# A change to a kernel

A Trainium2 kernel in raw Bass. Each change is traced through the code before it is run; then its result is given, and at the end why.

## The inputs

From the reference program:

~~~python
kernel_name = 'mk_seq_postln_d2_jaxref_r4_2c34e3'
~~~

The reference program's inputs, by name, type and shape:

~~~text
L0_attn_X: float32 [4, 1024, 256]
L0_attn_W_Q: float32 [8, 256, 32]
L0_attn_W_K: float32 [8, 256, 32]
L0_attn_W_V: float32 [8, 256, 32]
L0_attn_W_G: float32 [256, 256]
L0_attn_W_O: float32 [256, 256]
L0_attn_gn_weight: float32 [256]
L0_attn_gn_bias: float32 [256]
L0_ffn_w1_w: float32 [1024, 256]
L0_ffn_w1_s: float32 [1024]
L0_ffn_w2_w: float32 [1024, 256]
L0_ffn_w2_s: float32 [1024]
L0_ffn_h1_w: float32 [1024, 1024]
L0_ffn_h1_s: float32 [1024]
L0_ffn_h2_w: float32 [1024, 1024]
L0_ffn_h2_s: float32 [1024]
L0_ffn_w3_w: float32 [256, 1024]
L0_ffn_w3_s: float32 [256]
L1_attn_W_k: float32 [256, 256]
L1_attn_W_v: float32 [256, 256]
L1_attn_W_q: float32 [256, 256]
L1_ffn_W_r: float32 [256, 256]
L1_ffn_W_k: float32 [256, 256]
L1_ffn_W_v: float32 [256, 256]
L1_ffn_mu_r: float32 [256]
L1_ffn_mu_k: float32 [256]
~~~

## The kernel

This version passes the check below. Parts that the changes do not touch are left out, as marked.

~~~python
from contextlib import ExitStack
import concourse.bass as bass
from concourse import mybir
F32 = mybir.dt.float32
F32R = mybir.dt.float32r
I32 = mybir.dt.int32
ALU = mybir.AluOpType
ACT = mybir.ActivationFunctionType
AX_X = mybir.AxisListType.X
P = 128
BATCH, LENGTH, DIM = 4, 1024, 256
HEADS, HEAD = 8, 32
GROUPS, PER_GROUP = 2, 4
# ... lines 14 to 30 left out
class Steps:
    def __init__(self, eng, sem, per_chunk):
        self.eng, self.sem, self.per_chunk = eng, sem, per_chunk
    def begin(self, c):
        self.c, self.k = c, 0
    def done(self, ins):
        ins.then_inc(self.sem, 1)
        self.k += 1
# ... lines 39 to 42 left out
def build(nc, xT_d, x_d, rope_d, causal_d, ident_d, decay_d, wa_d, wo_d, gnw_d, gnb_d,
# ... lines 44 to 46 left out
    def sb(ctx, name, shape, dtype=F32):
        return ctx.enter_context(nc.sbuf_tensor(name, shape, dtype))
    def sem(ctx, name):
        return ctx.enter_context(nc.semaphore(name))
    with top:
        bank = [top.enter_context(nc.psum_tensor(f"bank{n}", [P, 512], F32)) for n in range(8)]
        ident = sb(top, "ident", [P, P])
        inv_pow = sb(top, "inv_pow", [P, 2 * HEADS])
# ... lines 55 to 82 left out
        def row_stats(steps, r, rows):
            for b in rows:
                ins = nc.vector.bn_stats(out=stats[:, b, :], in_=r[:, b, :])
            steps.done(ins)
        def layernorm(dve, steps, r, mv, rstd, ve_ready, rstd_ready, c, done_sem, meanwhile=None,
                      have_stats=False):
            if not have_stats:
                steps.wait()
                row_stats(steps, r, range(BATCH))
            steps.wait()
            nc.vector.tensor_tensor(mv[:, :, 0], stats[:, :, 1], stats[:, :, 4], ALU.add)
            nc.vector.tensor_tensor(spread[:], stats[:, :, 1], stats[:, :, 4], ALU.subtract)
            steps.done(nc.vector.tensor_tensor(mv[:, :, 1], stats[:, :, 2], stats[:, :, 5], ALU.add))
            steps.wait()
            nc.vector.tensor_scalar(mv[:, :, 0], mv[:, :, 0], 0.5, None, ALU.mult)
            nc.vector.tensor_tensor(spread[:], spread[:], spread[:], ALU.mult)
            steps.done(nc.vector.tensor_scalar(mv[:, :, 1], mv[:, :, 1], 1.0 / DIM, EPS, ALU.mult, ALU.add))
            steps.wait()
            nc.vector.scalar_tensor_tensor(out=mv[:, :, 1], in0=spread[:], scalar=0.25, in1=mv[:, :, 1],
                                           op0=ALU.mult, op1=ALU.add).then_inc(ve_ready, 1)
# ... lines 103 to 109 left out
        def moments(steps, r, mv, ve_ready):
            steps.wait()
            row_stats(steps, r, range(BATCH))
            steps.wait()
            nc.vector.tensor_tensor(mv[:, :, 0], stats[:, :, 1], stats[:, :, 4], ALU.add)
            nc.vector.tensor_tensor(spread[:], stats[:, :, 1], stats[:, :, 4], ALU.subtract)
            steps.done(nc.vector.tensor_tensor(mv[:, :, 1], stats[:, :, 2], stats[:, :, 5], ALU.add))
            steps.wait()
            nc.vector.tensor_scalar(mv[:, :, 0], mv[:, :, 0], -0.5, None, ALU.mult)
            nc.vector.tensor_tensor(spread[:], spread[:], spread[:], ALU.mult)
            steps.done(nc.vector.tensor_scalar(mv[:, :, 1], mv[:, :, 1], 1.0 / DIM, EPS, ALU.mult, ALU.add))
            steps.wait()
            nc.vector.scalar_tensor_tensor(out=mv[:, :, 1], in0=spread[:], scalar=0.25, in1=mv[:, :, 1],
                                           op0=ALU.mult, op1=ALU.add).then_inc(ve_ready, 1)
        def inverse_root(steps, x, y, z):
            steps.wait()
            steps.done(nc.vector.tensor_scalar(y.bitcast(I32), x.bitcast(I32), 1, None, ALU.arith_shift_right))
            steps.wait()
            steps.done(nc.vector.tensor_scalar(y.bitcast(I32), y.bitcast(I32), -1, 0x5F3759DF, ALU.mult, ALU.add))
            for _ in range(3):
                steps.wait()
                steps.done(nc.vector.tensor_tensor(z, y, y, ALU.mult))
                steps.wait()
                steps.done(nc.vector.scalar_tensor_tensor(out=z, in0=z, scalar=-0.5, in1=x,
                                                          op0=ALU.mult, op1=ALU.mult))
                steps.wait()
                steps.done(nc.vector.scalar_tensor_tensor(out=y, in0=z, scalar=1.5, in1=y,
                                                          op0=ALU.add, op1=ALU.mult))
# ... lines 138 to 141 left out
        with ExitStack() as ctx:
# ... lines 143 to 146 left out
            decay = sb(ctx, "decay", [P, GROUPS, P])
# ... lines 148 to 151 left out
            qk = sb(ctx, "qk", [P, 2, BATCH, 2 * DIM])
            turned = sb(ctx, "turned", [P, 2 * DIM])
            qkT = sb(ctx, "qkT", [P, 2, BATCH, 4, P])
            v = sb(ctx, "v", [P, 2, BATCH, DIM])
            gate = sb(ctx, "gate", [P, 2, BATCH, DIM])
            gate_b = sb(ctx, "gate_b", [P, BATCH, DIM])
            v_mean = sb(ctx, "v_mean", [P, KD, HEADS])
            probs = sb(ctx, "probs", [P, 2, PER_GROUP, 2, GROUPS, P])
# ... lines 160 to 166 stand in the diff
            r1 = (sb(ctx, "r1", [P, BATCH, DIM]), y4)
            look = sb(ctx, "look", [P, PIECE])
            mv1 = sb(ctx, "mv1", [P, BATCH, 2])
            rstd1 = sb(ctx, "rstd1", [P, BATCH])
            shift1 = sb(ctx, "shift1", [P, BATCH])
            const_in = sem(ctx, "const_in")
# ... lines 173 to 177 left out
            v_done = sem(ctx, "v_done")
            gate_done = sem(ctx, "gate_done")
            wv_mean = sem(ctx, "wv_mean")
            wv_done = sem(ctx, "wv_done")
            gw_done = sem(ctx, "gw_done")
            rope_done = sem(ctx, "rope_done")
            turn_done = sem(ctx, "turn_done")
            t_done = sem(ctx, "t_done")
# ... lines 186 to 191 stand in the diff
            var_done = sem(ctx, "var_done")
            rgn_done = sem(ctx, "rgn_done")
            sum_done = sem(ctx, "sum_done")
            state_done = sem(ctx, "state_done")
            ysq_done = sem(ctx, "ysq_done")
            z_done = sem(ctx, "z_done")
# ... lines 198 to 200 left out
            r1_done = sem(ctx, "r1_done")
# ... lines 202 to 218 left out
            def banks_of(n, b):
                return bank[2 * b:2 * b + 2] if isinstance(n, int) and n == 0 else bank[0:2]
# ... lines 221 to 231 left out
            def _(sp):
# ... lines 233 to 246 left out
                sp.dma_start(ident[:], ident_d).then_inc(const_in, 16)
# ... lines 248 to 251 left out
                sp.dma_start(gnw[:], gnw_d.broadcast_to([P, DIM])).then_inc(const_in, 16)
                sp.dma_start(gnb[:], gnb_d.broadcast_to([P, DIM])).then_inc(const_in, 16)
# ... lines 254 to 263 left out
                def body(c, parity, more_x):
# ... lines 265 to 269 left out
                    if not (isinstance(c, int) and c < 2):
                        store(c - 2, parity)
                    if not (isinstance(c, int) and c == 0):
                        sp.wait_ge(r1_done, c * 2)
# ... lines 274 to 281 left out
                for dst, col in ((w1r, COL_W1), (w2r, COL_W2), (w3r, COL_W3)):
                    n = dst.shape[1] * dst.shape[2]
                    sp.dma_start(dst[:].bitcast(F32).rearrange("p k n -> p (k n)"),
                                 ffn_s[:, col:col + n]).then_inc(w123_in, 16)
# ... lines 286 to 288 left out
                sp.dma_start(s3[:], s3_d.broadcast_to([P, DIM])).then_inc(ffn_in, 16)
# ... lines 290 to 299 left out
            def _(pe):
                def project(n, parity, b):
                    if b == 0:
                        pe.wait_ge(xT_in[parity], loaded(n, parity))
                    if not (isinstance(n, int) and n == 0):
                        pe.wait_ge(rope_done, n * BATCH + b)
                        pe.wait_ge(v_done, n * BATCH + b)
                        pe.wait_ge(gate_done, n * BATCH + b)
                    for half in range(2):
                        if isinstance(n, int) and n == 0 and b == 0:
# ... lines 310 to 318 left out
                def turn(n, parity, b):
                    pe.wait_ge(rope_done, n * BATCH + b + 1)
                    if not (isinstance(n, int) and n == 0):
                        pe.wait_ge(probs_done, n * 8)
                    elif b == 0:
                        pe.wait_ge(v_done, BATCH)
                        pe.wait_ge(gate_done, BATCH)
                        pe.wait_ge(rope_done, BATCH)
                    for t in range(4):
                        ins = nc.tensor.transpose(bank[4 + b][:, t * P:t * P + P],
                                                  qk[:, parity, b, t * P:t * P + P], ident[:])
                    ins.then_inc(t_done, 1)
                def scores(c, parity, r):
                    if r == 0:
                        pe.wait_ge(qkT_done, c * BATCH + BATCH)
                    else:
                        pe.wait_ge(probs_done, c * 8 + 4)
                    for b2 in range(2):
                        for g in range(GROUPS):
                            for j in range(PER_GROUP):
                                rows = slice(HEAD * j, HEAD * j + HEAD)
                                col = (b2 * GROUPS + g) * P
                                ins = nc.tensor.matmul(bank[4 + j][:, col:col + P],
# ... lines 342 to 376 stand in the diff
                                                      z[:, b, k * P:k * P + P], ident[:])
                        ins.then_inc(zt_ps, 1)
                def out_product(c):
                    pe.wait_ge(zT_done, c * 2 + 2)
                    for b in range(BATCH):
                        for k in range(KD):
                            ins = nc.tensor.matmul(bank[2 + b // 2][:, (b % 2) * DIM:(b % 2) * DIM + DIM],
# ... lines 384 to 386 left out
                            ins.then_inc(wo_ps, 1)
                def body(c, parity, follow, attend, more, more2):
                    n, other = c + 1, 1 - parity
                    if attend:
                        scores(c, parity, 0)
                    if more:
# ... lines 393 to 400 stand in the diff
                        turn_z(c - 1, attend)
                    if more:
                        project(n, other, 3)
                    if follow:
                        out_product(c - 1)
                    if more:
# ... lines 407 to 417 stand in the diff
                pe.wait_ge(const_in, 16 * N_CONST)
                for b in range(BATCH):
                    turn(0, 0, b)
                schedule1(pe, body)
            @block.scalar
            def _(act):
                def value_gate(n, parity, b):
                    act.wait_ge(proj_done, n * BATCH + b + 1)
                    pb = banks_of(n, b)[1]
                    nc.scalar.copy(v[:, parity, b, :], pb[:, 0:DIM]).then_inc(v_done, 1)
# ... lines 428 to 442 stand in the diff
                        ins = nc.scalar.activation(r1[parity][:, b, :], r1[parity][:, b, :], ACT.Identity,
                                                   scale=rstd1[:, b:b + 1], bias=shift1[:, b:b + 1])
                    ins.then_inc(ln1_done, 1)
                def z_out(c):
                    for k in range(KD):
                        act.wait_ge(zt_ps, c * 2 + k + 1)
                        nc.scalar.copy(zT[:, k, :], bank[2 + k][:]).then_inc(zT_done, 1)
                def turned_out(n, parity, b):
                    act.wait_ge(t_done, n * BATCH + b + 1)
                    nc.scalar.copy(qkT[:, parity, b, :, :], bank[4 + b][:].rearrange("p (t n) -> p t n", t=4)
# ... lines 453 to 455 left out
                def add_low_bits(c):
                    act.wait_ge(low_bits, c + 1)
                    nc.scalar.activation(look[:], look[:].bitcast(I32), ACT.Copy,
                                         accum_out=low_sum[:, bass.ds(c, 1)]).then_inc(low_added, 1)
                def body(c, parity, follow, attend, more, more2):
                    n, other = c + 1, 1 - parity
# ... lines 462 to 469 stand in the diff
                        value_gate(n, other, 2)
                    if follow:
                        z_out(c - 1)
                    if more:
                        value_gate(n, other, 3)
# ... lines 475 to 485 stand in the diff
                            look_load(c + 1)
                    else:
                        normalise(c - 1, other)
                for b in range(BATCH):
                    value_gate(0, 0, b)
                look_load(0)
# ... lines 492 to 496 left out
            def _(pool):
                nc.gpsimd.memset(inv_pow[:], -0.5).then_inc(pow_ready, 1)
                for b in range(BATCH):
                    nc.gpsimd.memset(state[:, b, :, :], 0.0).then_inc(state_done, 1)
                pool.wait_ge(pow_ready, 1)
                pool.wait_ge(state_done, BATCH)
                pool.wait_ge(const_in, 16 * N_CONST)
                def gate_norm(c, parity, h):
                    rows = slice(2 * h, 2 * h + 2)
                    pool.wait_ge(gate_done, c * BATCH + 2 * h + 2)
                    if not (isinstance(c, int) and c == 0):
                        pool.wait_ge(z_done, (c - 1) * 2 + h + 1)
                    nc.gpsimd.tensor_tensor(gate_b[:, rows], gate[:, parity, rows],
                                            gnb[:].unsqueeze(1).broadcast_to([P, 2, DIM]), ALU.mult).then_inc(gw_done, 1)
                    pool.wait_ge(gw_done, c * 4 + 2 * h + 1)
                    nc.gpsimd.tensor_tensor(gate[:, parity, rows], gate[:, parity, rows],
# ... lines 513 to 521 stand in the diff
                def group_root(c, h):
                    rows = slice(2 * h, 2 * h + 2)
                    pool.wait_ge(var_done, c * 2 + h + 1)
                    nc.gpsimd.tensor_tensor(rgn[:, rows].rearrange("p b h -> p (b h)"),
                                            var[:, rows].rearrange("p b h -> p (b h)"),
                                            inv_pow[:, 0:2 * HEADS], ALU.pow).then_inc(rgn_done, 1)
                def root(c):
                    pool.wait_ge(ve1, c + 1)
                    if not (isinstance(c, int) and c == 0):
# ... lines 531 to 534 left out
                def body(c, parity, follow, attend, more, more2):
                    if attend:
                        gate_norm(c, parity, 0)
                    if follow:
                        group_root(c - 1, 1)
                    if attend:
# ... lines 541 to 548 left out
                    if follow:
                        root(c - 1)
                    if attend:
# ... lines 552 to 555 left out
            def _(dve):
                norms = [Steps(dve, gn_steps[h], N_GN) for h in range(2)]
                ln1 = Steps(dve, ln1_steps, N_LN1)
                def centre_values(k):
                    w = wa[:, k, 2 * DIM:3 * DIM].rearrange("p (h e) -> p h e", e=HEAD)
                    nc.vector.tensor_reduce(v_mean[:, k, :], w, AX_X, ALU.add).then_inc(wv_mean, 1)
                    dve.wait_ge(wv_mean, k + 1)
                    nc.vector.scalar_tensor_tensor(out=w, in0=v_mean[:, k, :].unsqueeze(2).broadcast_to([P, HEADS, HEAD]),
                                                   scalar=-1.0 / HEAD, in1=w, op0=ALU.mult,
                                                   op1=ALU.add).then_inc(wv_done, 1)
                def rotate(n, parity, b):
# ... lines 567 to 569 left out
                    pb = banks_of(n, b)
                    raw = pb[0][:].rearrange("p (e two) -> p e two", two=2)
                    sin = rope[:, parity, 1, :].rearrange("p (e two) -> p e two", two=2)
                    tur = turned[:].rearrange("p (e two) -> p e two", two=2)
                    q = qk[:, parity, b, :]
                    nc.vector.tensor_tensor(q, pb[0][:], rope[:, parity, 0, :], ALU.mult)
                    if not (isinstance(n, int) and n == 0 and b == 0):
# ... lines 577 to 580 left out
                    nc.vector.tensor_tensor(q, q, turned[:], ALU.add).then_inc(rope_done, 1)
                def masked(c, r):
                    dve.wait_ge(scores_done, c * 2 + r + 1)
                    for j in range(PER_GROUP):
                        nc.vector.tensor_tensor(
                            probs[:, r, j, :, :, :].rearrange("p b g n -> p (b g) n"),
                            bank[4 + j][:].rearrange("p (x n) -> p x n", n=P),
# ... lines 588 to 594 stand in the diff
                    dve.wait_ge(var_sum, c * 2 + h + 1)
                    nc.vector.tensor_scalar(vflat, vflat, 1.0 / HEAD, EPS, ALU.mult, ALU.add).then_inc(var_done, 1)
                def gated(c, parity, h):
                    steps = norms[h]
# ... lines 599 to 618 stand in the diff
                    if not (isinstance(c, int) and c < 2):
                        dve.wait_ge(x1_out[parity], (c - parity) * 8)
                    for n in range(2):
                        dve.wait_ge(wo_ps, c * 2 + n + 1)
                        nc.vector.tensor_tensor(r1[parity][:, 2 * n:2 * n + 2, :],
                                                bank[2 + n][:].rearrange("p (b d) -> p b d", b=2),
                                                xtok[:, parity, 2 * n:2 * n + 2, :], ALU.add).then_inc(r1_done, 1)
                def norm_stats(c, parity):
                    ln1.begin(c)
                    dve.wait_ge(r1_done, c * 2 + 2)
                    if not (isinstance(c, int) and c == 0):
# ... lines 630 to 632 left out
                    nc.vector.tensor_tensor(mv1[:, :, 0], stats[:, :, 1], stats[:, :, 4], ALU.add)
                    nc.vector.tensor_tensor(spread[:], stats[:, :, 1], stats[:, :, 4], ALU.subtract)
                    ln1.done(nc.vector.tensor_tensor(mv1[:, :, 1], stats[:, :, 2], stats[:, :, 5], ALU.add))
# ... lines 636 to 638 left out
                    ln1.done(nc.vector.tensor_scalar(mv1[:, :, 1], mv1[:, :, 1], 1.0 / DIM, EPS, ALU.mult, ALU.add))
                    ln1.wait()
                    nc.vector.scalar_tensor_tensor(out=mv1[:, :, 1], in0=spread[:], scalar=0.25, in1=mv1[:, :, 1],
                                                   op0=ALU.mult, op1=ALU.add).then_inc(ve1, 1)
# ... lines 643 to 647 left out
                def body(c, parity, follow, attend, more, more2):
                    n, other = c + 1, 1 - parity
                    if attend:
                        masked(c, 0)
                    if follow:
# ... lines 653 to 655 left out
                    if follow:
                        gated(c - 1, other, 1)
                    if attend:
                        masked(c, 1)
                        spread_of(c, 0)
                    else:
                        dve.wait_ge(low_added, CHUNKS)
                        nc.vector.tensor_reduce(low_all[:], low_sum[:], AX_X, ALU.add).then_inc(low_done, 1)
# ... lines 664 to 667 left out
                    if attend:
# ... lines 669 to 671 left out
                    if follow:
                        residual(c - 1, other)
                        norm_stats(c - 1, other)
                    if attend:
# ... lines 676 to 728 left out
        with ExitStack() as ctx:
# ... lines 730 to 758 left out
            def bank_of(n):
                return bank[(n if n < KH else n + 2) % 4]
# ... lines 761 to 770 left out
            def along_j(x):
                return x.unsqueeze(2).broadcast_to([P, HALF, BS, BS])
            def along_i(x):
                return x.unsqueeze(3).broadcast_to([P, HALF, BS, BS])
# ... lines 775 to 823 left out
            def tensor_program(pe, narrow_w):
# ... lines 825 to 831 left out
                def weight(col, k, n, a, z):
                    return t["ffn"][:, col + k * n + a:col + k * n + z]
                def transposes(src, lo, ps):
                    for k in range(KD):
                        for b in range(BATCH):
                            ins = nc.tensor.transpose(bank[lo + k][:, b * P:b * P + P], src[:, b, k * P:k * P + P],
                                                      ident[:])
# ... lines 839 to 842 left out
                def product(out, pairs, first=True, last=True):
                    for n, (a, b) in enumerate(pairs):
                        ins = nc.tensor.matmul(out, a, b, start=(first and n == 0), stop=(last and n == len(pairs) - 1))
                    return ins
                def up(c, tiles, first=False):
                    if tiles[0] == 0:
# ... lines 849 to 851 left out
                    for m in tiles:
# ... lines 853 to 855 left out
                        elif m == 1 and not (isinstance(c, int) and c < 3):
                            pe.wait_ge(gated4, (c - 2) * 2)
                        elif m == 5 and not first:
                            pe.wait_ge(scaled_done, c * 2)
                        elif m == 2 and not (isinstance(c, int) and c == 0):
# ... lines 861 to 864 left out
                        cols = slice(m * P, m * P + P)
                        for n in range(2):
# ... lines 867 to 872 left out
                            ins = product(bank[pair(m) + n][:], pairs)
# ... lines 874 to 904 left out
                def down(c):
# ... lines 906 to 910 left out
                    for b in range(BATCH):
                        rows = slice(b * P, b * P + P)
                        out = bank[b // 2][:, (b % 2) * DIM:(b % 2) * DIM + DIM]
                        if narrow_w:
                            pairs = [(x[:, k, rows], w3r[:, k, :]) for k in range(KH) for x in (t["a_hi"], t["a_lo"])]
# ... lines 916 to 919 left out
                        else:
                            ins = product(out, [(t["a"][:, k, rows], weight(COL_W3, k, DIM, 0, DIM)) for k in range(KH)])
                        if b % 2:
                            ins.then_inc(w3_ps, 1)
                def scan_inputs(c, ffn):
                    pe.wait_ge(x2T_done, c * 2 + 2)
                    for b in range(BATCH):
# ... lines 927 to 929 left out
                        elif b == 3:
                            pe.wait_ge(kvq_done, c * 2 * BATCH + 4)
                        for n, (a, z) in enumerate(((0, 512), (512, 768))):
                            ins = product(bank[lo + n][:, 0:z - a],
                                          [(wide_b[:, k, b * P:b * P + P], wkvq[:, k, a:z]) for k in range(KD)])
                        ins.then_inc(kvq_ps, 1)
                def by_row(src, w, lo, ps):
                    for b in range(BATCH):
                        ins = product(bank[lo + b // 2][:, (b % 2) * DIM:(b % 2) * DIM + DIM],
# ... lines 939 to 941 left out
                def mix_in(c):
                    pe.wait_ge(mixk_done, c * 2 + 2)
                    for m in range(KD):
                        product(bank[4 + m][:], [(wk[:, k, m * P:m * P + P], wide_a[:, k, :]) for k in range(KD)]
# ... lines 946 to 948 left out
                def body(i, ffn, scan, mix, more):
                    c, d = i - 1, i - 2
                    if ffn:
                        up(i, range(2, KH - 1), first=not scan)
# ... lines 953 to 957 left out
                    if ffn:
                        up(i, [KH - 1])
# ... lines 960 to 982 left out
                    if ffn:
                        hidden(i, 1, 2)
                        if more:
                            if mix:
                                pe.wait_ge(sig_done, d * 2 + 2)
                            elif scan:
# ... lines 989 to 992 left out
                        if more:
                            up(i + 1, range(2))
                        down(i)
                x1_transposed(0)
                up(0, range(2))
                schedule(pe, body)
            def scalar_program(act, narrow_w):
# ... lines 1000 to 1004 left out
                def evacuate(dst, lo, c, ps, done):
                    for k in range(KD):
                        act.wait_ge(ps, c * 2 + k + 1)
                        nc.scalar.copy(dst[:, k, :], bank[lo + k][:]).then_inc(done, 1)
# ... lines 1009 to 1012 left out
                def product_hi(c, m):
                    act.wait_ge(prod_done, c * KH + m + 1)
                    nc.scalar.copy(t["a_hi"][:, m, :], t["whole"][:, m % 4, :]).then_inc(hi_done, 1)
# ... lines 1016 to 1027 left out
                def body(i, ffn, scan, mix, more):
                    c, d = i - 1, i - 2
                    started = isinstance(i, int) and i == 0
                    if mix and not ffn:
                        scan_tanh(d, BATCH - 1, 1)
                    if ffn:
                        for m in range(KH):
# ... lines 1035 to 1048 left out
                            nc.scalar.activation(dst, bank[pair(m)][:], ACT.Silu, scale=s1[:, m:m + 1]
# ... lines 1050 to 1058 left out
                    elif scan:
                        evacuate(wide_b, 6, c, x2T_ps, x2T_done)
                    def silu_tanh():
# ... lines 1062 to 1065 left out
                        nc.scalar.activation(tmp[:, HALF:NB, :, :].rearrange("p n i j -> p (n i j)"),
                                             t["Sq"][:].rearrange("p b d -> p (b d)"), ACT.Square
                                             ).then_inc(sq_tanh, 1)
                    def kvq_out(b):
# ... lines 1070 to 1073 left out
                        nc.scalar.copy(kvq[:, b, 0:512], bank[lo][:]).then_inc(kvq_done, 1)
                        nc.scalar.copy(kvq[:, b, 512:768], bank[lo + 1][:, 0:DIM]).then_inc(kvq_done, 1)
# ... lines 1076 to 1079 left out
                    def normalise(r, rstd, shift, ready, done):
# ... lines 1081 to 1084 left out
                        ins.then_inc(done, 1)
                    def mix_parts():
                        nc.scalar.copy(x3T[:, :, :, 0], x3T[:, :, :, P]).then_inc(x3T_col, 1)
                        act.wait_ge(x3T_col, d + 1)
                        for k in range(KD):
                            act.wait_ge(x3T_ps, d * 2 + k + 1)
                            nc.scalar.copy(x3T[:, k, :, 1:P + 1], bank[4 + k][:].rearrange("p (b n) -> p b n", b=BATCH)
                                           ).then_inc(x3T_done, 1)
                        act.wait_ge(x3T_done, d * 2 + 2)
                        if not (isinstance(i, int) and i == 2):
# ... lines 1095 to 1104 left out
                    if scan:
# ... lines 1106 to 1110 left out
                        nc.scalar.activation(tmp[:, 0:HALF, :, :].rearrange("p n i j -> p (n i j)").rearrange(
                            "p (b d) -> p b d", b=BATCH), kvq[:, :, 0:DIM], ACT.Square).then_inc(ksq_done, 1)
                    for n in range(2 * KH):
# ... lines 1114 to 1119 left out
                        if n == 2:
                            if mix:
                                mix_parts()
                            if scan:
                                nc.scalar.copy(t["x2res"][:], x2[:]).then_inc(x2_kept, 1)
# ... lines 1125 to 1131 left out
                        if n == KH - 1:
                            if mix:
                                act.wait_ge(dk_ps, d * 2 + 2)
                                for k in range(KD):
                                    nc.scalar.activation(wide_a[:, k, :], bank[4 + k][:], ACT.Relu).then_inc(relu_done, 1)
                                act.wait_ge(relu_done, d * 2 + 2)
                                for k in range(KD):
                                    nc.scalar.activation(wide_a[:, k, :], wide_a[:, k, :], ACT.Square).then_inc(kact_done, 1)
                                if isinstance(i, int) and i == 2:
# ... lines 1141 to 1143 left out
                                for r in range(2):
                                    act.wait_ge(dr_ps, d * 2 + r + 1)
                                    nc.scalar.activation(y4[:, 2 * r:2 * r + 2, :],
                                                         bank[6 + r][:].rearrange("p (b d) -> p b d", b=2),
# ... lines 1148 to 1154 left out
            def gpsimd_program(pool, narrow_w):
                t = tn if narrow_w else tw
                def root(dst, src, n, expo, ready, done, c):
                    pool.wait_ge(ready, c + 1)
                    nc.gpsimd.tensor_tensor(dst, src, expo[:, 0:n], ALU.pow).then_inc(done, 1)
                def root_and_shift(n, ready, rooted, done, c):
# ... lines 1161 to 1164 left out
                    nc.gpsimd.tensor_tensor(shift[:], rstd[:], mv[:, :, 0], ALU.mult).then_inc(done, 1)
                def help_step(c, s):
                    for hf in range(2):
                        q, st = half_blocks(t, s, hf)[2:4]
# ... lines 1169 to 1173 left out
                        nc.gpsimd.tensor_tensor(sq, st, along_j(q), ALU.mult).then_inc(readq_done, 1)
# ... lines 1175 to 1181 left out
                def body(i, ffn, scan, mix, more):
# ... lines 1183 to 1194 left out
                    last = isinstance(i, int) and i == CHUNKS
# ... lines 1196 to 1206 left out
            def vector_program(dve, narrow_w):
# ... lines 1208 to 1211 left out
                nc.vector.tensor_scalar(nu_r[:], mu_r[:], -1.0, 1.0, ALU.mult, ALU.add).then_inc(prep, 1)
                nc.vector.tensor_scalar(nu_k[:], mu_k[:], -1.0, 1.0, ALU.mult, ALU.add).then_inc(prep, 1)
                for k in range(KD):
                    for col in (0, P):
                        nc.vector.memset(x3T[:, k, :, col], 0.0).then_inc(prep, 1)
# ... lines 1217 to 1250 left out
                def parts(s, hf):
                    k, v, q, st, _ = half_blocks(t, s, hf)
# ... lines 1253 to 1257 left out
                def read_out(c, s, hf, steps):
                    k, v, q, st, w = parts(s, hf)
                    dve.wait_ge(post_tanh, c * 8 + 2 * s + hf + 1)
                    steps.done(nc.vector.tensor_tensor(w, st, along_j(q), ALU.mult))
                    steps.wait()
                    nc.vector.tensor_reduce(Sq[:, s, hf * HALF * BS:(hf + 1) * HALF * BS].rearrange(
                        "p (n i) -> p n i", i=BS), w, AX_X, ALU.add).then_inc(sq_done, 1)
                def update(c, s, hf):
                    k, v, q, st, w = parts(s, hf)
# ... lines 1267 to 1276 left out
                    nc.vector.tensor_tensor(st, st, w, ALU.add).then_inc(pre_tanh, 1)
# ... lines 1278 to 1281 left out
                def last_step(c, s):
                    for hf in range(2):
                        k, v, q, st, dl = half_blocks(t, s + 1, hf)
# ... lines 1285 to 1291 left out
                    for hf in range(2):
# ... lines 1293 to 1295 left out
                        nc.vector.tensor_tensor(st, st, outer, ALU.add).then_inc(pre_tanh, 1)
                        nc.vector.tensor_reduce(Sq[:, s, hf * HALF * BS:(hf + 1) * HALF * BS].rearrange(
                            "p (n i) -> p n i", i=BS), sq, AX_X, ALU.add).then_inc(sq_done, 1)
# ... lines 1299 to 1317 left out
                def mix_inputs(d, n, dst, mu, done):
                    for k in range(KD):
                        dve.wait_ge(part_done, d * 4 + 2 * n + k + 1)
                        w = dst[:, k, :].rearrange("p (b n) -> p b n", b=BATCH)
                        nc.vector.scalar_tensor_tensor(out=w, in0=x3T[:, k, :, 1:P + 1], scalar=mu[:, k:k + 1],
                                                       in1=w, op0=ALU.mult, op1=ALU.add).then_inc(done, 1)
                def mix_result(d):
                    ln4.begin(d)
                    for n in range(2):
# ... lines 1327 to 1329 left out
                        nc.vector.scalar_tensor_tensor(out=w, in0=w, scalar=1.0,
                                                       in1=bank[4 + n][:].rearrange("p (b d) -> p b d", b=2),
                                                       op0=ALU.add, op1=ALU.mult).then_inc(gated4, 1)
# ... lines 1333 to 1338 left out
                def ffn_out(c, meanwhile=None):
                    ln2.begin(c)
                    dve.wait_ge(x1res_in, (c + 1) * 16)
                    for n in range(2):
# ... lines 1343 to 1348 left out
                        nc.vector.tensor_tensor(w, w, t["x1res"][:, 2 * n:2 * n + 2, :], ALU.add).then_inc(r2_done, 1)
# ... lines 1350 to 1452 left out
def kernel(**inputs):
# ... lines 1454 to 1457 left out
    def tiles(w):
# ... lines 1459 to 1495 left out
~~~

## The check

Each version is built for the chip and then run in the instruction-level simulator with its race detector on. The run must end, and the outputs must be finite and agree with the reference within bounds. A version can fail by a data race, a semaphore race, a deadlock, NaN or inf, wrong values, a read of memory that it has not written, or a refusal by the build. The simulator fills memory that was never written with NaN and refuses most reads of bytes that still belong to an earlier tile.

## Change 1, to the kernel above

~~~diff
--- before.py
+++ after.py
@@ -160,7 +160,9 @@
             state = sb(ctx, "state", [P, BATCH, GROUPS, P])
             var = sb(ctx, "var", [P, BATCH, HEADS])
             rgn = sb(ctx, "rgn", [P, BATCH, HEADS])
-            y_up = sb(ctx, "y_up", [P, BATCH, 2 * DIM])
+            y = sb(ctx, "y", [P, BATCH, DIM])
+            up = sb(ctx, "up", [P, BATCH, DIM])
+            yT = sb(ctx, "yT", [P, 2 * GROUPS, P])
             z = sb(ctx, "z", [P, BATCH, DIM])
             ysq = sb(ctx, "ysq", [P, BATCH, DIM])
             zT = sb(ctx, "zT", [P, KD, TOK])
@@ -186,6 +188,10 @@
             qkT_done = sem(ctx, "qkT_done")
             scores_done = sem(ctx, "scores_done")
             probs_done = sem(ctx, "probs_done")
+            up_ps = sem(ctx, "up_ps")
+            up_out = sem(ctx, "up_out")
+            yT_ps = sem(ctx, "yT_ps")
+            yT_out = sem(ctx, "yT_out")
             y_done = sem(ctx, "y_done")
             y_out = sem(ctx, "y_out")
             var_sum = sem(ctx, "var_sum")
@@ -342,35 +348,47 @@
                                                        qkT[rows, parity, 2 * r + b2, 2 + g, :],
                                                        qkT[rows, parity, 2 * r + b2, g, :], start=True, stop=True)
                     ins.then_inc(scores_done, 1)
-                def outputs(c, parity, b, follow):
-                    pe.wait_ge(v_done, c * BATCH + b + 1)
-                    pe.wait_ge(state_done, c * BATCH + b + 1)
-                    if b < 2:
+                def outputs(c, parity, r, follow):
+                    pe.wait_ge(v_done, c * BATCH + 2 * r + 2)
+                    if r == 0:
                         if follow:
-                            pe.wait_ge(y_out, (c - 1) * BATCH + b + 3)
+                            pe.wait_ge(up_out, c * 2)
                     elif follow:
-                        pe.wait_ge(r1_done, (c - 1) * 2 + b - 1)
+                        pe.wait_ge(r1_done, (c - 1) * 2 + 2)
                     else:
-                        pe.wait_ge(y_out, c * BATCH + b - 1)
-                    pb = bank[2 + b % 2]
-                    for g in range(GROUPS):
-                        nc.tensor.matmul(pb[:, DIM + g * P:DIM + g * P + P],
-                                               qk[:, parity, b, DIM + g * P:DIM + g * P + P],
+                        pe.wait_ge(up_out, c * 2 + 1)
+                    tiles = [(2 * r + b2, g, (b2 * GROUPS + g) * P) for b2 in range(2) for g in range(GROUPS)]
+                    for b, g, col in tiles:
+                        ins = nc.tensor.matmul(bank[3][:, col:col + P], qk[:, parity, b, DIM + g * P:DIM + g * P + P],
                                                v[:, parity, b, g * P:g * P + P], start=True, stop=True)
-                    for g in range(GROUPS):
-                        nc.tensor.matmul(pb[:, g * P:g * P + P], qkT[:, parity, b, g, :], state[:, b, g, :],
-                                         start=True, stop=False, skip_group_check=True)
+                    ins.then_inc(up_ps, 1)
+                    pe.wait_ge(state_done, c * BATCH + 2 * r + 2)
+                    if r == 0:
+                        if follow:
+                            pe.wait_ge(y_out, c * 2)
+                    elif not follow:
+                        pe.wait_ge(y_out, c * 2 + 1)
+                    for n, (b, g, col) in enumerate(tiles):
+                        nc.tensor.matmul(bank[2][:, col:col + P], state[:, b, g, :], qkT[:, parity, b, g, :],
+                                         start=(n == 0), stop=False, skip_group_check=True)
+                    pe.wait_ge(probs_done, c * 8 + 4 * r + 4)
+                    for b, g, col in tiles:
                         for j in range(PER_GROUP):
                             h = g * PER_GROUP + j
-                            if g == 0 and b % 2 == 0:
-                                pe.wait_ge(probs_done, c * 8 + 4 * (b // 2) + j + 1)
-                            ins = nc.tensor.matmul(pb[:, h * HEAD:h * HEAD + HEAD], probs[:, b // 2, j, b % 2, g, :],
-                                             v[:, parity, b, h * HEAD:h * HEAD + HEAD], start=False,
-                                             stop=(j == PER_GROUP - 1), skip_group_check=True)
+                            ins = nc.tensor.matmul(bank[2][HEAD * j:HEAD * j + HEAD, col:col + P],
+                                                   v[:, parity, b, h * HEAD:h * HEAD + HEAD],
+                                                   probs[:, r, j, b - 2 * r, g, :], start=False, stop=True,
+                                                   skip_group_check=True)
+                    ins.then_inc(yT_ps, 1)
+                def turn_back(c, r):
+                    pe.wait_ge(yT_out, c * 2 + r + 1)
+                    for x in range(2 * GROUPS):
+                        ins = nc.tensor.transpose(bank[2][:, x * P:x * P + P], yT[:, x, :], ident[:])
                     ins.then_inc(y_done, 1)
                 def turn_z(c, attend):
                     pe.wait_ge(z_done, c * 2 + 2)
-                    pe.wait_ge(y_out, (c + 1) * BATCH + (2 if attend else 0))
+                    pe.wait_ge(y_out, (c + 1) * 2 + (1 if attend else 0))
+                    pe.wait_ge(up_out, (c + 1) * 2 + (1 if attend else 0))
                     for k in range(KD):
                         for b in range(BATCH):
                             ins = nc.tensor.transpose(bank[2 + k][:, b * P:b * P + P],
@@ -393,8 +411,8 @@
                         project(n, other, 1)
                     if attend:
                         outputs(c, parity, 0, follow)
-                        outputs(c, parity, 1, follow)
                         scores(c, parity, 1)
+                        turn_back(c, 0)
                     if more:
                         project(n, other, 2)
                     if follow:
@@ -407,11 +425,11 @@
                         for b in range(BATCH):
                             turn(n, other, b)
                     if attend:
-                        outputs(c, parity, 2, follow)
+                        outputs(c, parity, 1, follow)
                     if more2:
                         project(c + 2, parity, 0)
                     if attend:
-                        outputs(c, parity, 3, follow)
+                        turn_back(c, 1)
                 for b in range(BATCH):
                     project(0, 0, b)
                 project(1, 1, 0)
@@ -428,15 +446,26 @@
                     if b % 2 == 0 and not (isinstance(n, int) and n < 2):
                         act.wait_ge(z_done, (n - 2) * 2 + b // 2 + 1)
                     nc.scalar.activation(gate[:, parity, b, :], pb[:, DIM:2 * DIM], ACT.Silu).then_inc(gate_done, 1)
-                def y_copy(c, b):
-                    act.wait_ge(y_done, c * BATCH + b + 1)
+                def first_copies(c, r):
+                    rows = slice(2 * r, 2 * r + 2)
+                    act.wait_ge(up_ps, c * 2 + r + 1)
                     if not (isinstance(c, int) and c == 0):
-                        act.wait_ge(sum_done, (c - 1) * BATCH + b + 1)
-                        if b % 2 == 0:
-                            act.wait_ge(z_done, (c - 1) * 2 + b // 2 + 1)
-                            act.wait_ge(var_sum, (c - 1) * 2 + b // 2 + 1)
-                    nc.scalar.activation(ysq[:, b, :], bank[2 + b % 2][:, 0:DIM], ACT.Square).then_inc(ysq_done, 1)
-                    nc.scalar.copy(y_up[:, b, :], bank[2 + b % 2][:]).then_inc(y_out, 1)
+                        act.wait_ge(sum_done, (c - 1) * BATCH + 2 * r + 2)
+                    nc.scalar.copy(up[:, rows], bank[3][:].rearrange("p (b d) -> p b d", b=2)).then_inc(up_out, 1)
+                    act.wait_ge(yT_ps, c * 2 + r + 1)
+                    if not (isinstance(c, int) and c == 0 and r == 0):
+                        act.wait_ge(y_done, c * 2 + r)
+                    nc.scalar.copy(yT[:], bank[2][:].rearrange("p (x n) -> p x n", n=P)).then_inc(yT_out, 1)
+                def y_copy(c, r):
+                    rows = slice(2 * r, 2 * r + 2)
+                    turned_y = bank[2][:].rearrange("p (b d) -> p b d", b=2)
+                    act.wait_ge(y_done, c * 2 + r + 1)
+                    if not (isinstance(c, int) and c == 0):
+                        act.wait_ge(var_sum, (c - 1) * 2 + r + 1)
+                    nc.scalar.activation(ysq[:, rows], turned_y, ACT.Square).then_inc(ysq_done, 1)
+                    if not (isinstance(c, int) and c == 0):
+                        act.wait_ge(z_done, (c - 1) * 2 + r + 1)
+                    nc.scalar.copy(y[:, rows], turned_y).then_inc(y_out, 1)
                 def normalise(c, parity):
                     act.wait_ge(rs1, c + 1)
                     for b in range(BATCH):
@@ -462,8 +491,8 @@
                     if more:
                         value_gate(n, other, 1)
                     if attend:
+                        first_copies(c, 0)
                         y_copy(c, 0)
-                        y_copy(c, 1)
                     if follow and not (isinstance(c, int) and c == 1):
                         normalise(c - 2, parity)
                     if more:
@@ -475,11 +504,11 @@
                         for b in range(BATCH):
                             turned_out(n, other, b)
                     if attend:
-                        y_copy(c, 2)
+                        first_copies(c, 1)
                     if more2:
                         value_gate(c + 2, parity, 0)
                     if attend:
-                        y_copy(c, 3)
+                        y_copy(c, 1)
                         add_low_bits(c)
                         if more:
                             act.wait_ge(low_added, c + 1)
@@ -513,9 +542,9 @@
                                             gnw[:].unsqueeze(1).broadcast_to([P, 2, DIM]),
                                             ALU.mult).then_inc(gw_done, 1)
                 def move_state(c, b):
-                    pool.wait_ge(y_out, c * BATCH + b + 1)
+                    pool.wait_ge(up_out, c * 2 + b // 2 + 1)
                     st = state[:, b, :, :].rearrange("p g e -> p (g e)")
-                    nc.gpsimd.tensor_tensor(st, st, y_up[:, b, DIM:2 * DIM], ALU.add).then_inc(sum_done, 1)
+                    nc.gpsimd.tensor_tensor(st, st, up[:, b], ALU.add).then_inc(sum_done, 1)
                     pool.wait_ge(sum_done, c * BATCH + b + 1)
                     nc.gpsimd.tensor_tensor(st, st, decay[:].rearrange("p g e -> p (g e)"),
                                             ALU.mult).then_inc(state_done, 1)
@@ -588,7 +617,7 @@
                             causal[:].unsqueeze(1).broadcast_to([P, 4, P]), ALU.mult).then_inc(probs_done, 1)
                 def spread_of(c, h):
                     rows = slice(2 * h, 2 * h + 2)
-                    dve.wait_ge(ysq_done, c * BATCH + 2 * h + 2)
+                    dve.wait_ge(ysq_done, c * 2 + h + 1)
                     vflat = var[:, rows].rearrange("p b h -> p (b h)")
                     nc.vector.tensor_reduce(vflat, ysq[:, rows].rearrange("p b (h e) -> p (b h) e", e=HEAD),
                                             AX_X, ALU.add).then_inc(var_sum, 1)
@@ -599,20 +628,19 @@
                     steps.begin(c)
                     rows = slice(2 * h, 2 * h + 2)
                     dve.wait_ge(rgn_done, c * 2 + h + 1)
-                    dve.wait_ge(y_out, c * BATCH + 2 * h + 2)
-                    yh = y_up[:, rows, 0:DIM].rearrange("p b (h e) -> p b h e", e=HEAD)
-                    for b in range(2):
-                        ins = nc.vector.tensor_tensor(
-                            yh[:, b], yh[:, b], rgn[:, 2 * h + b, :].unsqueeze(2).broadcast_to([P, HEADS, HEAD]), ALU.mult)
-                    steps.done(ins)
+                    dve.wait_ge(y_out, c * 2 + h + 1)
+                    yh = y[:, rows].rearrange("p b (h e) -> p (b h) e", e=HEAD)
+                    steps.done(nc.vector.tensor_tensor(
+                        yh, yh, rgn[:, rows].rearrange("p b h -> p (b h)").unsqueeze(2).broadcast_to(
+                            [P, 2 * HEADS, HEAD]), ALU.mult))
                     steps.wait()
                     dve.wait_ge(gw_done, c * 4 + 2 * h + 2)
-                    steps.done(nc.vector.tensor_tensor(y_up[:, rows, 0:DIM], y_up[:, rows, 0:DIM],
+                    steps.done(nc.vector.tensor_tensor(y[:, rows], y[:, rows],
                                                        gate[:, parity, rows], ALU.mult))
                     if not (isinstance(c, int) and c == 0):
                         dve.wait_ge(zt_ps, c * 2)
                     steps.wait()
-                    nc.vector.tensor_tensor(z[:, rows], y_up[:, rows, 0:DIM], gate_b[:, rows], ALU.add).then_inc(z_done, 1)
+                    nc.vector.tensor_tensor(z[:, rows], y[:, rows], gate_b[:, rows], ALU.add).then_inc(z_done, 1)
                     steps.end()
                 def residual(c, parity):
                     dve.wait_ge(xtok_in[parity], loaded(c, parity))
~~~

### Trace

1. The diff in order.
 - Allocations: `y_up` (8192 B per partition) becomes `y` 4096, `up` 4096 and `yT` 2048, so growth is 2 KiB. No total can be formed from the printed lines.
 - Semaphores: `up_ps`, `up_out`, `yT_ps`, `yT_out` are new.
 - PE `outputs`: now per pair r. It writes k·v products to bank 3 and transposed outputs to bank 2. `turn_back` is new, and `turn_z` waits on new counts.
 - PE body: `outputs(c,0)`, `scores(c,1)`, `turn_back(c,0)`; later `outputs(c,1)`, `project(c+2,0)`, `turn_back(c,1)`.
 - ACT: `first_copies` and `y_copy` per pair, with the body adapted.
 - Pool `move_state`: waits on `up_out`, reads `up`.
 - DVE `spread_of` and `gated`: counts per pair, `y` in place of `y_up`.

2. Shapes of the transposed product. `nc.tensor.matmul(bank[2][:, col:col + P], state[:, b, g, :], qkT[...])` gives state.T @ qT: 128 features by 128 tokens. The probs product has stationary `v[..., 32 columns]` and moving `probs[:, r, j, b - 2 * r, g, :]`, so the result is [32, 128] on partitions 32j. Head h = 4g + j sits at feature 32j of group g. `turn_back` turns tile x = 2·b2 + g into columns 256·b2 + 128·g, which is the `p (b d)` view that `y_copy` reads. The arithmetic agrees with the removed form.

3. Does the accumulation survive with only one start? The first of four state matmuls has `start=(n == 0)`; it covers all 128 partitions. The Trainium skill's PSUM page says it clears the bits of the bank over the quadrants written. Tiles 1 to 3 therefore overwrite and set their bits. The probs matmuls, all `start=False`, add in their quadrant and columns. Each quadrant of each column range was written by the state matmul first, so no stale data enters. Output starts 0/32/64/96 are legal column tiles, and all operands use full 128 rows, so no two row tiles share the bank. Bank 3's four `start=True` products accumulate nothing afterwards.

4. Bank 3 reuse. c=0, r=0: `turn(0,0,0)` has waited for `v_done`, `gate_done` and `rope_done` at 4, so the initial projections in banks 2 and 3 are consumed. c=0, r=1: `up_out >= 1`. c=5, r=0: `up_out >= 10`, both copies of chunk 4. c=5, r=1: `r1_done >= 10`, after the residual read both banks. `turn_z(4, True)` waits `up_out >= 11` and `y_out >= 11`, the r=0 copies of chunk 5. Each count matches two increments per chunk.

5. Bank 2 reuse. c=5, r=0 waits `y_out >= 10`; the Square read precedes the copy that increments it on ScalarE's FIFO queue. `turn_back` waits `yT_out >= 2c+r+1` before overwriting what `first_copies` reads. `yT` is rewritten after `y_done >= 2c+r`, when earlier transposes have finished. The new bank accesses are ordered.

6. Can the order lock up? Middle chunk: PE issues `outputs(c,0)`, `scores(c,1)`, `turn_back(c,0)`. ACT does the `up` copy, the yT copy, then `y_copy`. `outputs(c,0)` needs `probs_done >= 8c+4`, which `scores(c,1)` needs anyway. `outputs(c,1)` needs 8c+8; `turn(n)` asks the same earlier, and in the last chunk `masked(c,1)` supplies it on DVE from `scores(c,1)` already issued. `project(c+2,0)` lies between `outputs(c,1)` and `turn_back(c,1)`; ACT has `value_gate(c+2,0)` between `first_copies(c,1)` and `y_copy(c,1)`, so both sides match. At c=0, r=1, `y_out >= 1` comes from `y_copy(0,0)`, earlier in ACT's order. No cycle appears in the printed lines.

7. SBUF buffers on DVE and ACT. `ysq` rows are rewritten after `var_sum >= 2(c-1)+r+1`; `y` rows after `z_done` of the same half; `up` rows after `sum_done >= 4(c-1)+2r+2`, covering both batch rows. `spread_of` waits `ysq_done >= 2c+h+1`, and `gated` waits `y_out >= 2c+h+1`; both equal one increment per half. The merged `(b h) e` view is contiguous, and rgn broadcasts to [P, 16, 32]. `up` is in SBUF, so Pool may read it.

8. State, read side. The four memsets give `state_done` 4, and each chunk adds 4. The state matmul waits `c * BATCH + 2 * r + 2`: for c=1, r=0 that is 6, i.e. rows 0 and 1 updated once. It therefore sees no value that is too old.

9. State, overwrite side. Does Pool's update of `state` wait for PE to have read it? `move_state(c, b)` waits `up_out >= c * 2 + b // 2 + 1`, then issues `nc.gpsimd.tensor_tensor(st, st, up[:, b], ALU.add)`. `up_out` comes from ACT's copy, which waits `up_ps >= c * 2 + r + 1`. `up_ps` is incremented by the last k·v matmul. On PE the state matmuls come after that: `ins.then_inc(up_ps, 1)`, then `pe.wait_ge(state_done, ...)`, then `nc.tensor.matmul(bank[2]..., state[:, b, g, :], ...)`. The signal reaching Pool thus says nothing about the state reads.

10. The removed code for comparison: one bank held both halves, state matmuls came before the `y_done` increment, and `y_out` followed `y_done`. `move_state` waiting on `y_out` therefore covered the state read. The new wait drops exactly that cover.

11. Trial with c=0, r=0. PE finishes four up matmuls, `up_ps` = 1. ACT copies bank 3, `up_out` = 1. Pool adds into `state[:, 0]`. PE's reads of `state[:, 0]` and `state[:, 1]` follow in PE order, possibly early in time, but no semaphore connects their completion to Pool's write. At c=0, r=1, PE waits `y_out >= 1`, which ACT satisfies before `first_copies(0,1)`; again nothing runs from state read to Pool.

12. Could some other Pool wait order it? The only Pool waits reaching back past `yT_ps` of (c, h) go through `ysq_done`, `var_done` in `group_root(c, h)`. The position of `move_state` calls is left out (541 to 548, 552 to 555). If `group_root(c, 0)` precedes `move_state(c, 0)`, the r=0 half would be covered by chance. For r=1, `group_root(c - 1, 1)` runs under `follow`, in the next body, so a `move_state(c, 2)` in its own chunk's body has no such cover; `root(c - 1)` concerns the previous chunk. `move_state` itself is printed whole and has no wait on `yT_ps`, `yT_out` or `y_done`.

13. Weighing. Banks, counts, accumulation and queue order close. The remaining fault is the unordered pair: TensorE reading `state` as stationary operand and GpSimd overwriting it after `up_out`. If Pool got there first, values would also be wrong, but the race detector should report the missing order earlier. The reservation is the unseen placement of the `move_state` calls. The forecast is a data race on `state`.

Verdict before the run: it fails with a data race (chance of passing: 12 in 100).

### Result

The version failed with a data race.

~~~text
RaceCondition: Single-core race (core 0)
WRITE(state) without proper synchronization with prior op READ(state) which is PE instruction #61, but this WRITE is only synchronized with PE instructions through #60.
Prior Instruction I-276 :  PE Matmult wait:S[state_done]>=2 out=[dt.float32@bank2_set:[[512, 128], [1, 128]]] in=[dt.float32@qkT_set:[[4096, 128], [1, 128]], dt.float32@state_set:[[1024, 128], [1, 128]]] start_tensor_calc=True stop_tensor_calc=False tile_size=(128, 128) tile_position=(0, 0) 
Current Instruction I-1731 :  PL TensorTensor wait:S[up_out]>=1 out=[dt.float32@state_set:[[1024, 128], [1, 256]]] in=[dt.float32@state_set:[[1024, 128], [1, 256]], dt.float32@up_set:[[1024, 128], [1, 256]]] op=AluOpType.add  update:S[sum_done]++1
~~~

## Trying a fix

Steps 9 to 11 found this: PE #61, with `start_tensor_calc=True`, is the first state matmul, and Pool's add after `up_out` >= 1 reaches only #60. The repair must carry the state reads' completion to Pool; `yT_ps` follows them, so `move_state` should also wait for it.

~~~diff
--- before.py
+++ after.py
@@ -544,4 +544,5 @@
                 def move_state(c, b):
                     pool.wait_ge(up_out, c * 2 + b // 2 + 1)
+                    pool.wait_ge(yT_ps, c * 2 + b // 2 + 1)
                     st = state[:, b, :, :].rearrange("p g e -> p (g e)")
                     nc.gpsimd.tensor_tensor(st, st, up[:, b], ALU.add).then_inc(sum_done, 1)
~~~

`yT_ps` rises once per pair on the last probs matmul, after the pair's state reads in PE order, so the count `c * 2 + b // 2 + 1` covers them. The `up_out` wait still orders the read of `up`. The new dependence on `probs_done` could close a cycle only through Pool work placed later; the printed order shows none, and the old `y_out` wait depended on the probs too. A second hidden fault is the main remaining risk. Chance of passing: 86 in 100.

The patched version passed the check.

The pass confirms that `yT_ps` supplies the missing order in the simulator; the patched version was not run on a chip. The patch cures the fault, but also makes `move_state` wait for the probs matmuls, giving up the overlap of Pool's state update with them. A semaphore raised on the last state matmul would be a narrower mend. The order of the `move_state` calls is left out, so freedom from deadlock rests on the run.

## Why change 1 failed

The deciding rule is that a semaphore orders only work up to its increment, and the code gives that order. Before the change, the increment that led to Pool's wait followed the state matmuls. The Trainium skill's TensorE page says MATMULs start and complete in program order, and its overview calls unsynchronized access to the same memory a real hazard, so a chip is exposed too; whether Pool would get ahead there was not tried.

The trace in hindsight. Step 9 decided it and holds; step 11's trial matches the reported pair. The word "only" in step 12 is too wide: the wait `up_out >= 2c+2` in `move_state(c, 2)` also reaches back past `yT_ps` of (c, 0), since ACT runs `first_copies(c, 0)` before `first_copies(c, 1)`. That wait stands before the writes of rows 2 and 3, so it does not order the reported pair. The `z_done` wait of `gate_norm(c + 1, 0)` reaches back past `yT_ps` of (c, 0) as well, and the `ve1` wait of `root(c)` past that of both pairs; the body of chunk c + 1 makes both calls. Step 12 left open a chance cover from `group_root`, because the placement of the `move_state` calls is left out; the result shows that the reported write had none.

To carry over. When one completion signal is split in two, or a consumer's wait moves to an earlier one, list the reads and writes the old signal also covered, and check that each access that must come after them is still ordered after them, by that wait or by another.
